# A change to a kernel

A Trainium2 kernel in raw Bass. Each change is traced through the code before it is run; then its result is given, and at the end why.

## The inputs

The reference program's inputs, by name, type and shape:

~~~text
L0_attn_x: float32 [8, 512, 256]
L0_attn_w_disp: float32 [256, 256]
L0_attn_b_disp: float32 [256]
L0_attn_w_val: float32 [256, 256]
L0_attn_b_val: float32 [256]
L0_attn_rel_pos_emb: float32 [32, 16]
L0_attn_w_state: float32 [16, 16]
L0_attn_b_state: float32 [16]
L0_attn_w_strain: float32 [16, 16]
L0_attn_b_strain: float32 [16]
L0_attn_w_state_i: float32 [16, 16]
L0_attn_w_state_j: float32 [16, 16]
L0_attn_w_pos: float32 [16, 16]
L0_attn_w_bond_out: float32 [16, 1]
L0_attn_b_bond_out: float32 [1]
L0_attn_w_damage: float32 [16, 16]
L0_attn_b_damage: float32 [16]
L0_attn_w_damage_out: float32 [16, 1]
L0_attn_b_damage_out: float32 [1]
L0_attn_w_cproj: float32 [256, 256]
L0_attn_b_cproj: float32 [256]
L0_ffn_gate_w: float32 [256, 64]
L0_ffn_gate_b: float32 [64]
L0_ffn_w1: float32 [64, 256, 1024]
L0_ffn_b1: float32 [64, 1024]
L0_ffn_w2: float32 [64, 1024, 256]
L0_ffn_b2: float32 [64, 256]
L1_attn_Wq: float32 [256, 256]
L1_attn_Wk: float32 [256, 256]
L1_attn_Wv: float32 [256, 256]
L1_attn_Wo: float32 [256, 256]
L1_attn_bo: float32 [256]
L1_attn_rel_emb: float32 [17]
L1_ffn_gate_W: float32 [256, 8]
L1_ffn_W1: float32 [8, 256, 128]
L1_ffn_b1: float32 [8, 128]
L1_ffn_W2: float32 [8, 128, 256]
L1_ffn_b2: float32 [8, 256]
L1_ffn_Ws1: float32 [256, 128]
L1_ffn_bs1: float32 [128]
L1_ffn_Ws2: float32 [128, 256]
L1_ffn_bs2: float32 [256]
L1_ffn_route_scale: float32 []
~~~

## The kernel

This version passes the check below. Parts that the changes do not touch are left out, as marked.

~~~python
from contextlib import ExitStack
import numpy as np
import concourse.bass as bass
from concourse import mybir
FP32 = mybir.dt.float32
BF16 = mybir.dt.bfloat16
U32 = mybir.dt.uint32
ALU = mybir.AluOpType
ACT = mybir.ActivationFunctionType
AX = mybir.AxisListType
P = 128
B, S, D = 8, 512, 256
TPB = S // P
DC = D // P
# ... lines 15 to 36 left out
def load_phase(core, x_dram, scratch):
    nc = core.nc
    with ExitStack() as ctx:
        x_in = core.semaphore("x_in")
        zeroed = core.semaphore("zeroed")
        spare_zeroed = core.semaphore("spare_zeroed")
        block = ctx.enter_context(nc.Block())
        @block.sync
        def _(sp):
            sp.dma_start(core.x[:, TPB:(B + 1) * TPB, :],
                         x_dram.rearrange("b (j p) d -> p (b j) d", p=P)).then_inc(x_in, 16)
            sp.wait_ge(spare_zeroed, 1)
            per = TPB
            for rows in scratch:
                view = rows.rearrange("(n p r) d -> n p r d", p=P, r=per)
                for m in range(rows.shape[0] // (P * per)):
                    sp.dma_start(view[m], core.x[:, (B + 1) * TPB:, :]).then_inc(core.cleared, 16)
                    core.clears += 1
            sp.wait_ge(x_in, 16)
        @block.gpsimd
        def _(pool):
            nc.gpsimd.memset(core.x[:, (B + 1) * TPB:, :], 0.0).then_inc(spare_zeroed, 1)
            nc.gpsimd.memset(core.x[:, 0:TPB, :], 0.0)
            nc.gpsimd.memset(core.ident[:, :], 0.0).then_inc(zeroed, 1)
            pool.wait_ge(zeroed, 1)
            nc.gpsimd.affine_select(out=core.ident[:, :], in_=core.ident[:, :], compare_op=ALU.not_equal,
                                    fill=1.0, base=0, pattern=[[-1, P]], channel_multiplier=1)
# ... lines 64 to 73 left out
class Norm:
    def __init__(self, core, ctx, name, xn_buffers=1, pad=0):
        nc = core.nc
        self.core, self.nc = core, nc
        sb = lambda n, s: ctx.enter_context(nc.sbuf_tensor(f"{name}_{n}", s, FP32))
        sem = lambda n: core.semaphore(f"{name}_{n}")
# ... lines 80 to 86 left out
        self.xn_t = [sb(f"xn_t{k}", [P, DC, pad + S]) for k in range(2)]
# ... lines 88 to 94 left out
    def dve_stats(self, i):
# ... lines 96 to 102 left out
        nc.vector.tensor_scalar(self.var_eps[:, :], self.mean_var[:, :, 1], EPS, None,
                                ALU.add).then_inc(self.var_ready, 1)
# ... lines 105 to 127 left out
    def dve_copy_t(self, i, k, guard=True, chunks=range(DC)):
# ... lines 129 to 132 left out
        for c in chunks:
            nc.vector.wait_ge(self.t_ready, i * DC + c + 1)
            nc.vector.tensor_copy(self.xn_t[k][:, c, self.pad:], self.tp[:, :]).then_inc(self.t_copied, 1)
    def wait_xn_t(self, eng, i):
        eng.wait_ge(self.t_copied, (i + 1) * DC)
def ffn1_phase(core, name, gate_w, w1, b1, w2, b2, ws1, bs1, ws2, bs2, route_scale):
# ... lines 139 to 144 left out
    with ctx:
        sb = lambda n, s, dt=FP32: ctx.enter_context(nc.sbuf_tensor(f"{name}_{n}", s, dt))
        ps = lambda n, s: ctx.enter_context(nc.psum_tensor(f"{name}_{n}", s, FP32))
        sem = lambda n: core.semaphore(f"{name}_{n}")
# ... lines 149 to 185 left out
        def _(sp):
            def load(dst, src, **kind):
                sp.dma_start(dst, src, **kind).then_inc(loaded, 16)
# ... lines 189 to 299 left out
        def _(dve):
            def gates(i, k):
# ... lines 302 to 324 left out
                nc.vector.tensor_tensor(gate[k][:, :, 0:E], part[0][:, :, :], part[1][:, :, :],
                                        ALU.add).then_inc(gate_ready, 1)
# ... lines 327 to 329 left out
            def add(i, k, n):
# ... lines 331 to 372 left out
def attn1_phase(core, name, parts_dram, wq, wk, wv, wo, bo, rel_emb):
    nc = core.nc
    NH = 16
# ... lines 376 to 388 left out
    TB = 2
# ... lines 390 to 393 left out
    with ctx:
        sb = lambda n, s, dt=FP32: ctx.enter_context(nc.sbuf_tensor(f"{name}_{n}", s, dt))
        ps = lambda n, s: ctx.enter_context(nc.psum_tensor(f"{name}_{n}", s, FP32))
        sem = lambda n: core.semaphore(f"{name}_{n}")
# ... lines 398 to 423 left out
        t_ps = [ps(f"t_ps{k}", [P, S]) for k in range(TB)]
# ... lines 425 to 453 left out
        out_ready = sem("out_ready")
# ... lines 455 to 510 left out
        def _(pe):
# ... lines 512 to 560 left out
            def values(i, k, m):
                t, h = divmod(m, NH)
                group, g = divmod(h, HG)
                wait_copied(i, m)
                if h == 0:
                    pe.wait_ge(o_copied, i * TPB + t + 1)
                for kb in range(t + 1):
                    last = nc.tensor.matmul(o_ps[g * VC:(g + 1) * VC, group * P:(group + 1) * P],
                                            v_sb[k][:, kb, h, :], prob_t[:, m % TR, kb * P:(kb + 1) * P],
                                            start=kb == 0, stop=kb == t)
                last.then_inc(pv_done, 1)
# ... lines 572 to 584 left out
            def output(n):
# ... lines 586 to 589 left out
                nc.tensor.matmul(misc[:, D:2 * D], ones[:, :], bo_sb[:, :], start=False,
                                 stop=True).then_inc(out_ready, 1)
# ... lines 592 to 641 left out
        def _(act):
            def empty(i, m):
# ... lines 644 to 646 left out
                nc.scalar.copy(prob_t[:, m % TR, 0:(t + 1) * P],
                               t_ps[m % TB][:, 0:(t + 1) * P]).then_inc(t_act, 1)
# ... lines 649 to 679 left out
        def _(dve):
# ... lines 681 to 709 left out
            def empty(i, m):
# ... lines 711 to 713 left out
                nc.vector.tensor_copy(prob_t[:, m % TR, 0:(t + 1) * P],
                                      t_ps[m % TB][:, 0:(t + 1) * P]).then_inc(t_dve, 1)
# ... lines 716 to 718 left out
            def divide(n):
# ... lines 720 to 723 left out
                nc.vector.tensor_tensor(ctx_sb[:, :].rearrange("p (h d) -> p h d", d=HD), o[:, :, 0:HD],
                                        inv[:, :, :].broadcast_to([P, NH, HD]), ALU.mult).then_inc(ctx_ready, 1)
# ... lines 726 to 728 left out
            def add_out(n, xt):
                dve.wait_ge(out_ready, n + 1)
                nc.vector.tensor_tensor(xt, misc[:, D:2 * D], xt, ALU.add).then_inc(out_added, 1)
# ... lines 732 to 795 left out
CAP = 128
class Sparse:
    def __init__(self, core, ctx, experts):
        nc = core.nc
        self.rows_in = nc.dram_tensor("rows_in", (experts * CAP, D), FP32, kind="Internal").ap()
        self.rows_out = nc.dram_tensor("rows_out", (experts * CAP, D), FP32, kind="Internal").ap()
def ffn0_phase(core, sparse, name, gate_w, gate_b, w1, b1, w2, b2):
# ... lines 803 to 805 left out
    R = 4
    NT = B * TPB
    NK = TPB * TOP
    ctx = ExitStack()
    with ctx:
        sb = lambda n, s, dt=FP32: ctx.enter_context(nc.sbuf_tensor(f"{name}_{n}", s, dt))
        sem = lambda n: core.semaphore(f"{name}_{n}")
# ... lines 813 to 819 left out
        def load_weights(sp, s, e):
            sp.dma_start(w1_sb[s][:, :, :], w1[e, :, :].rearrange("(c p) h -> p c h", p=P)).then_inc(w_loaded[s], 16)
            sp.dma_start(w2_sb[s][:, :, :], w2[e, :, :].rearrange("(c p) d -> p c d", p=P)).then_inc(w_loaded[s], 16)
            sp.dma_start(b2_sb[s][:, :], b2[bass.ds(e, 1), :].rearrange("o d -> (o d)").partition_broadcast(P)).then_inc(w_loaded[s], 16)
# ... lines 824 to 826 left out
def route(core, sparse, name, gate_w, gate_b, E, best, valid, place, load_weights, R):
    nc = core.nc
    NK = TPB * TOP
    NB = 4
    ctx = ExitStack()
    with ctx:
        sb = lambda n, s, dt=FP32: ctx.enter_context(nc.sbuf_tensor(f"{name}_{n}", s, dt))
        ps = lambda n, s: ctx.enter_context(nc.psum_tensor(f"{name}_{n}", s, FP32))
        sem = lambda n: core.semaphore(f"{name}_{n}")
# ... lines 836 to 840 left out
        before = sb("before", [P, P], BF16)
# ... lines 842 to 926 left out
        def _(dve):
# ... lines 928 to 935 left out
            def step(turn, k):
# ... lines 937 to 986 left out
                nc.vector.tensor_tensor(target[k][:, :, :], over[:, :, :], expert[:, :, :], ALU.add).then_inc(target_ready, 1)
# ... lines 988 to 992 left out
def experts(core, sparse, name, b1, E, H, R, w1_sb, w2_sb, b2_sb, w_loaded, load_weights):
# ... lines 994 to 997 left out
    with ctx:
        sb = lambda n, s, dt=FP32: ctx.enter_context(nc.sbuf_tensor(f"{name}_{n}", s, dt))
        ps = lambda n, s: ctx.enter_context(nc.psum_tensor(f"{name}_{n}", s, FP32))
        sem = lambda n: core.semaphore(f"{name}_{n}")
# ... lines 1002 to 1004 left out
        rows = [sb(f"rows{s}", [P, D]) for s in range(R)]
# ... lines 1006 to 1008 left out
        t_ps = ps("t_ps", [P, 512])
# ... lines 1010 to 1026 left out
        def _(sp):
            def load_rows(s, e):
                sp.dma_start(rows[s][:, :], sparse.rows_in[bass.ds(e * CAP, CAP), :]).then_inc(x_loaded[s], 16)
# ... lines 1030 to 1040 left out
        def _(pool):
            with pool.Fori(0, E // 2) as pair:
                for k in range(2):
# ... lines 1044 to 1046 left out
                    pool.dma_start(sparse.rows_out[bass.ds(e * CAP, CAP), :], y_sb[k][:, :]).then_inc(y_stored[k], 16)
# ... lines 1048 to 1117 left out
        def _(dve):
# ... lines 1119 to 1121 left out
            def prepare(e, k):
# ... lines 1123 to 1126 left out
                nc.vector.tensor_copy(rows_t[k][:, :, :],
                                      t_ps[:, 0:D].rearrange("p (c q) -> p c q", q=P)).then_inc(x_copied, 1)
            def finish(e, k, s, stored):
# ... lines 1130 to 1132 left out
                nc.vector.tensor_tensor(y_sb[k][:, :], y_ps[k][:, 0:D], b2_sb[s][:, :], ALU.add).then_inc(y_copied, 1)
# ... lines 1134 to 1147 left out
def combine(core, sparse, name, best, valid, place):
    nc = core.nc
    NK = TPB * TOP
    ctx = ExitStack()
    with ctx:
        sb = lambda n, s, dt=FP32: ctx.enter_context(nc.sbuf_tensor(f"{name}_{n}", s, dt))
        sem = lambda n: core.semaphore(f"{name}_{n}")
        shifted = sb("shifted", [P, B, TOP, TPB])
        total = sb("total", [P, B, 1, TPB])
        index = [sb(f"index{k}", [P, NK], U32) for k in range(2)]
# ... lines 1158 to 1171 left out
        def _(pool):
            with pool.Fori(0, B // 2) as pair:
                for k in range(2):
# ... lines 1175 to 1177 left out
                    for n in range(NK):
                        nc.gpsimd.indirect_dma_start(
                            out=back[k][:, n, :], out_offset=None, in_=sparse.rows_out,
                            in_offset=bass.IndirectOffsetOnAxis(ap=index[k][:, n:n + 1], axis=0),
                            bounds_check=sparse.rows_out.shape[0] - 1, oob_is_err=False).then_inc(gathered[k], 16)
        @block.vector
        def _(dve):
            def fetch(i, k):
                nc.vector.drain()
                nc.vector.tensor_copy(gate[k][:, :], shifted[:, i, :, :].rearrange("p r j -> p (r j)"))
                nc.vector.tensor_copy(index[k][:, :], place[:, i, :, :].rearrange("p r j -> p (r j)")).then_inc(index_ready, 1)
            def use(i, k, count):
                nc.vector.drain()
                dve.wait_ge(gathered[k], count)
                for r in range(TOP):
                    if r:
                        nc.vector.drain()
                    for j in range(TPB):
                        xt = core.tile(i + 1, j)
                        nc.vector.scalar_tensor_tensor(out=xt, in0=back[k][:, r * TPB + j, :],
                                                       scalar=gate[k][:, r * TPB + j:r * TPB + j + 1], in1=xt,
                                                       op0=ALU.mult, op1=ALU.add)
            nc.vector.tensor_tensor(shifted[:, :, :, :], best[:, :, :, :],
                                    best[:, :, 0:1, :].broadcast_to([P, B, TOP, TPB]), ALU.subtract).then_inc(shift_ready, 1)
            dve.wait_ge(exp_ready, 1)
            nc.vector.tensor_tensor(total[:, :, :, :], shifted[:, :, 0:1, :], shifted[:, :, 1:2, :], ALU.add)
            nc.vector.drain()
            nc.vector.tensor_tensor(total[:, :, :, :], total[:, :, :, :], shifted[:, :, 2:3, :], ALU.add)
# ... lines 1206 to 1208 left out
            nc.vector.tensor_tensor(shifted[:, :, :, :], shifted[:, :, :, :],
                                    total[:, :, :, :].broadcast_to([P, B, TOP, TPB]), ALU.mult)
# ... lines 1211 to 1217 left out
            with dve.Fori(0, B // 2 - 1) as pair:
                for k in range(2):
                    i = pair * 2 + k
                    use(i, k, (pair + 1) * (16 * NK))
                    fetch(i + 2, k)
# ... lines 1223 to 1229 stand in the diff
    BD = w_state.shape[0]
    NH = D // BD
    HH = P // BD
    HALF = NH // HH
    PAD = WIN
    DG = 4
    NQ = WIN // DG
    STEPS = HALF * NQ
    PG = P // HH
    GSTEPS = PG // DG
    GROUPS = STEPS // GSTEPS
    QROWS = P // DG
    SPAN = 2 * WIN
    NBLK = S // WIN
# ... lines 1244 to 1250 stand in the diff
    FIN = 4
    FIRST = 13
# ... lines 1253 to 1258 stand in the diff
    with ctx:
# ... lines 1260 to 1272 stand in the diff
        COLS = 5 * BD
        SM = COLS + 5 + WIN
        W_BOND, W_DAMAGE, B_STATE, B_STRAIN, B_DAMAGE, POS = range(COLS, COLS + 6)
        small = sb("small", [BD, SM])
        rel_t = sb("rel_t", [BD, WIN])
        w_pos_sb = sb("w_pos", [BD, BD])
        select = sb("select", [BD, HH, BD])
        small_rep = sb("small_rep", [P, SM])
        diag = sb("diag", [P, HH, BD])
# ... lines 1282 to 1288 stand in the diff
        token_b = sb("token_b", [P, 4, HALF])
        bond_act_b = sb("bond_act_b", [P, HALF])
        win = sb("win", [P, P])
# ... lines 1292 to 1294 left out
        band_before = sb("band_before", [P, WIN])
        col_bond = sb("col_bond", [P, 2 * DG - 1, HH])
        col_damage = sb("col_damage", [P, 2 * DG - 1, HH])
        early = sb("early", [P, WIN])
# ... lines 1299 to 1303 left out
        xn_t = [sb(f"xn_t{k}", [P, DC, PAD + S]) for k in range(NX)]
        xm_t = sb("xm_t", [P, DC, S])
        a_sb = [sb(f"a{h}", [P, PAD + S]) for h in range(HALF)]
# ... lines 1307 to 1312 stand in the diff
        top = sb("top", [P, TPB * NH, 1])
# ... lines 1314 to 1320 stand in the diff
        dmg_ps = ps("dmg_ps", [P, S])
        q_ps = [ps(f"q_ps{h}", [P, S]) for h in range(HALF)]
        tok_ps = ps("tok_ps", [P, S])
        t_ps = ps("t_ps", [P, 512])
# ... lines 1325 to 1331 left out
        pads_ready = sem("pads_ready")
# ... lines 1333 to 1373 left out
        w_copied_act = sem("w_copied_act")
        w_copied_dve = sem("w_copied_dve")
        out_ready = sem("out_ready")
        ctx_ready = sem("ctx_ready")
        ctx_turned = sem("ctx_turned")
        ctx_copied = sem("ctx_copied")
        proj_ready = sem("proj_ready")
# ... lines 1381 to 1386 stand in the diff
            return dg // GSTEPS * PG + dg % GSTEPS
        def places(x, d):
            first = x[:, d + 1:d + 1 + S]
            return bass.AP(tensor=first.tensor, offset=first.offset, ap=[first.ap[0], [GSTEPS, DG], [1, S]])
        def finishing(s, stage):
            x, now = divmod(s - FIRST, FIN)
# ... lines 1393 to 1400 stand in the diff
        def softmax_batch(s, q):
            i, now = divmod(s, STEPS)
            return i - 1 if now == q and i > 0 else None
        @block.sync
        def _(sp):
            def load(dst, src, **kind):
                sp.dma_start(dst, src, **kind).then_inc(loaded, 16)
            sp.dma_start(rel_t[:, :], rel_pos.rearrange("w d -> d w"),
                         allow_slow_non_contiguous=True).then_inc(rel_loaded, 16)
            sp.dma_start(w_pos_sb[:, :], w_pos).then_inc(rel_loaded, 16)
            for n, w in enumerate((w_state, w_state_i, w_state_j, w_strain, w_damage)):
                sp.dma_start(small[:, n * BD:(n + 1) * BD], w).then_inc(rel_loaded, 16)
            sp.dma_start(small[:, W_BOND:W_BOND + 1], w_bond).then_inc(rel_loaded, 16)
            sp.dma_start(small[:, W_DAMAGE:W_DAMAGE + 1], w_damage_out).then_inc(rel_loaded, 16)
            for n, b in enumerate((b_state, b_strain, b_damage)):
                sp.dma_start(small[:, B_STATE + n:B_STATE + n + 1],
                             b.rearrange("(d o) -> d o", o=1)).then_inc(rel_loaded, 16)
            sp.dma_start(w_disp_sb[:, :, :], w_disp.rearrange("(c p) n -> p c n", p=P)).then_inc(disp_loaded, 16)
            load(b_disp_sb[:, :], b_disp.rearrange("(h p) -> p h", p=P), allow_slow_non_contiguous=True)
            load(w_val_sb[:, :, :, :, :].rearrange("p c h r d -> p c (h r d)"), w_val.rearrange("(c p) n -> p c n", p=P))
            load(b_val_sb[:, :, :, :].rearrange("p h r d -> p (h r d)"), b_val.partition_broadcast(P))
# ... lines 1422 to 1425 left out
            def skew_weights(j):
# ... lines 1427 to 1429 left out
                for a in range(BPT):
                    row = TPB * NH * SPAN
                    rows = bass.AP(tensor=skew_dram.tensor, offset=a * WIN * row + 1,
                                   ap=[[row + 1, WIN], [SPAN, TPB * NH], [1, WIN]])
                    sp.dma_start(rows, bond[j % 2][a * WIN:(a + 1) * WIN, :, :, :].rearrange(
                        "p j h w -> p (j h) w")).then_inc(skew_stored, 16)
                if j:
# ... lines 1437 to 1445 stand in the diff
        def _(pool):
            nc.gpsimd.memset(diag[:, :, :], 1.0)
            nc.gpsimd.memset(win[:, :], 1.0)
            nc.gpsimd.memset(band_before[:, :], 1.0 / WIN)
# ... lines 1450 to 1453 left out
            nc.gpsimd.affine_select(out=diag[:, :, :], in_=diag[:, :, :], compare_op=ALU.is_ge, fill=0.0,
                                    base=0, pattern=[[-BD, HH], [0, BD]], channel_multiplier=1)
# ... lines 1456 to 1458 left out
            nc.gpsimd.affine_select(out=diag[:, :, :], in_=diag[:, :, :], compare_op=ALU.is_ge, fill=0.0,
                                    base=BD - 1, pattern=[[BD, HH], [0, BD]], channel_multiplier=-1).then_inc(diag_ready, 1)
            nc.gpsimd.affine_select(out=win[:, :], in_=win[:, :], compare_op=ALU.is_ge, fill=0.0,
                                    base=WIN - 1, pattern=[[-1, P]], channel_multiplier=1)
            nc.gpsimd.affine_select(out=band_before[:, :], in_=band_before[:, :], compare_op=ALU.is_ge, fill=0.0,
                                    base=WIN - 1 - P, pattern=[[-1, WIN]], channel_multiplier=1)
            nc.gpsimd.affine_select(out=early[:, :], in_=early[:, :], compare_op=ALU.is_ge, fill=MASKED,
                                    base=-(WIN - 1), pattern=[[1, WIN]], channel_multiplier=1)
# ... lines 1467 to 1477 left out
            def damage_chunk(n):
                i, q = divmod(n, STEPS)
                h, dg = divmod(q, NQ)
# ... lines 1481 to 1484 left out
                nc.gpsimd.tensor_tensor(dmg_buf[n % RING][:, :, :], places(c_sb[h], first_place(dg)),
                                        c_sb[h][:, PAD:].unsqueeze(1).broadcast_to([P, DG, S]),
                                        ALU.subtract).then_inc(dmg_pre, 1)
            def less_top(j):
                rows = bond[j % 2][:, :, :, :].rearrange("p j h w -> p (j h) w")
                pool.wait_ge(top_ready, j + 1)
                nc.gpsimd.tensor_tensor(rows, rows, top[:, :, :].broadcast_to([P, TPB * NH, WIN]),
                                        ALU.subtract).then_inc(soft_ready, 1)
            normalise(0)
            for k in range(NX):
                nc.gpsimd.memset(xn_t[k][:, :, 0:PAD], 0.0)
            for h in range(HALF):
# ... lines 1497 to 1503 stand in the diff
                i, q = divmod(s, STEPS)
                if s + 1 < CHUNKS:
                    damage_chunk(s + 1)
                j = softmax_batch(s, 3)
                if j is not None:
# ... lines 1509 to 1512 left out
        def _(pe):
            def columns(n, kind):
                i, q = divmod(n, STEPS)
                g, part = divmod(n, GSTEPS)
                if kind == 0:
# ... lines 1518 to 1521 left out
                else:
                    buf, bank, col = dmg_buf, dmg_ps, col_damage
# ... lines 1524 to 1530 left out
                last.then_inc((bond_used, dmg_used)[kind], 1)
# ... lines 1532 to 1535 left out
                                               core.ident[:, :])
                last.then_inc(logits_turned, 1)
            def turn_weights(m):
# ... lines 1539 to 1545 stand in the diff
                    bank = (t_ps, o_ps)[hp // 4]
                    last = nc.tensor.transpose(bank[:, hp % 4 * P:(hp % 4 + 1) * P],
                                               skewed[:, x, hp * P:(hp + 1) * P], core.ident[:, :])
                last.then_inc(w_turned, 1)
            def sums(m):
# ... lines 1551 to 1576 stand in the diff
                for c in range(DC):
                    last = nc.tensor.transpose(o_ps[:, D + c * P:D + (c + 1) * P], ctx_sb[:, c * P:(c + 1) * P],
                                               core.ident[:, :])
# ... lines 1580 to 1593 left out
            def turn_means(i, c):
                pe.wait_ge(tok_copied, i * NTP + XM + c)
                for j in range(TPB):
                    last = nc.tensor.matmul(tok_ps[:, j * P:(j + 1) * P], xn[:, j, c * P:(c + 1) * P],
                                            (band if j else band_first)[:, :], start=True, stop=j == 0)
                    if j:
                        last = nc.tensor.matmul(tok_ps[:, j * P:j * P + WIN], xn[:, j - 1, c * P:(c + 1) * P],
                                                band_before[:, :], start=False, stop=True)
                last.then_inc(tok_ready, 1)
            def make_q(i, h):
                if i:
                    pe.wait_ge(bond_pre, (i - 1) * STEPS + (h + 1) * NQ)
                pe.wait_ge(tok_copied, i * NTP + XM + DC)
                for c in range(DC):
                    nc.tensor.matmul(q_ps[h][:, :], token_w[:, c, h, TO_Q, :], xn_t[i % NX][:, c, PAD:],
# ... lines 1609 to 1613 left out
            def make_a(i, h):
                pe.wait_ge(tok_copied, i * NTP + (A0, A1)[h])
                for c in range(DC):
                    nc.tensor.matmul(tok_ps[:, :], token_w[:, c, h, TO_A, :], xn_t[i % NX][:, c, PAD:],
# ... lines 1618 to 1628 left out
            def token_weights():
# ... lines 1630 to 1642 left out
                nc.tensor.matmul(o_ps[:, 0:WIN], select[:, :, :].rearrange("k h d -> k (h d)"), small[:, POS:],
# ... lines 1644 to 1651 left out
                for h in range(HALF):
                    for c in range(DC):
                        n = h * DC + c
                        nc.tensor.matmul(token_ps[n][:, :], w_disp_t[:, h, c, :], inner[:, :, :, :].rearrange("p n h d -> p (n h d)"),
                                         start=True, stop=True).then_inc(token_w_ready, 1)
                pe.wait_ge(loaded, LOADED)
                for n, (m, x) in enumerate(((inner[:, 0, :, :], b_disp_sb), (state_mats[:, STATE_J, :, :], b_state2),
                                            (state_mats[:, STATE_I, :, :], b_state2), (inner[:, 3, :, :], b_disp_sb))):
                    last = nc.tensor.matmul(dmg_ps[:, n * HALF:(n + 1) * HALF], flat(m), x[:, :], start=True, stop=True)
# ... lines 1661 to 1664 left out
            nc.tensor.matmul(t_ps[0:BD, 0:WIN], w_pos_sb[:, :], rel_t[:, :], start=True, stop=True).then_inc(pos_ready, 1)
# ... lines 1666 to 1670 left out
            pe.wait_ge(token_w_dve, HALF)
            pe.wait_ge(token_w_act, HALF)
# ... lines 1673 to 1676 left out
            pe.wait_ge(pads_ready, 1)
            for s in range(LAST):
                i, q = divmod(s, STEPS)
                g = group_done(s, 3)
                if g is not None:
                    turn_logits(g)
                m = finishing(s, 0)
                if is_tile(m):
                    turn_weights(m)
# ... lines 1686 to 1699 stand in the diff
                    make_c(i, 1)
                if i < B and q == Q1_Q:
                    make_q(i, 1)
# ... lines 1703 to 1717 left out
        def _(act):
            def gelu_bond(n):
                buf = bond_buf[n % RING]
                act.wait_ge(bond_pre, n + 1)
                h = n % STEPS // NQ
                nc.scalar.activation(buf[:, :, :], buf[:, :, :], ACT.Gelu, bias=bond_act_b[:, h:h + 1]).then_inc(bond_act, 1)
            def gelu_damage(n):
                buf = dmg_buf[n % RING]
# ... lines 1726 to 1737 left out
            def copy_turned(m):
                act.wait_ge(w_turned, m + 1)
                if m:
                    act.wait_ge(out_ready, m)
                nc.scalar.copy(turned[:, 0:4, :], t_ps[:, :].rearrange("p (n t) -> p n t", t=P)).then_inc(w_copied_act, 1)
            def copy_token_w(c):
                for h in range(HALF):
# ... lines 1745 to 1771 left out
        def _(dve):
            def bond_chunk(n):
                i, q = divmod(n, STEPS)
                h, dg = divmod(q, NQ)
                if dg == 0:
                    nc.vector.drain()
                    dve.wait_ge(q_ready, i * HALF + h + 1)
# ... lines 1779 to 1786 left out
            def combine(g):
# ... lines 1788 to 1791 left out
                nc.vector.scalar_tensor_tensor(out=logits[:, :], in0=tanh[:, :], scalar=-5.0,
                                               in1=bond_ps[g % 2][:, :], op0=ALU.mult,
                                               op1=ALU.add).then_inc(combined, 1)
            def copy_logits(g):
                j, part = divmod(g, GROUPS)
                h, at = part // 2, slice(part % 2 * PG, (part % 2 + 1) * PG)
                turned_g = bond_ps[g % 2][:, :].rearrange("p (j d h) -> p j h d", j=TPB, d=PG)
                dst = bond[j % 2][:, :, h * HH:(h + 1) * HH, at]
                dve.wait_ge(logits_turned, g + 1)
                if part == 0 and j >= 2:
                    dve.wait_ge(skew_stored, (j - 1) * 16 * BPT)
                nc.vector.scalar_tensor_tensor(out=dst[:, 0, :, :], in0=turned_g[:, 0, :, :], scalar=bond_b[:, 0:1],
                                               in1=early[:, at].unsqueeze(1).broadcast_to([P, HH, PG]),
                                               op0=ALU.add, op1=ALU.add)
                nc.vector.tensor_scalar(dst[:, 1:, :, :], turned_g[:, 1:, :, :], bond_b[:, 0:1], None,
                                        ALU.add).then_inc(logits_copied, 1)
# ... lines 1808 to 1813 left out
            def inverse_sums(j):
                dve.wait_ge(exp_done, j + 1)
                nc.vector.tensor_reduce(inv_sum[j % 2][:, :, :].rearrange("p j h -> p (j h)"),
                                        bond[j % 2][:, :, :, :].rearrange("p j h w -> p (j h) w"), AX.X, ALU.add)
                nc.vector.drain()
                nc.vector.reciprocal(inv_sum[j % 2][:, :, :], inv_sum[j % 2][:, :, :])
            def copy_turned(m):
                dve.wait_ge(w_turned, m + 1)
                if m:
                    dve.wait_ge(out_ready, m)
                nc.vector.tensor_copy(turned[:, 4:8, :], o_ps[:, :].rearrange("p (n t) -> p n t", t=P)).then_inc(w_copied_dve, 1)
            def divide(m):
                j, x = divmod(m, TPB)
                if x == 0:
                    nc.vector.drain()
                dve.wait_ge(out_ready, m + 1)
                if m:
                    dve.wait_ge(ctx_turned, m)
                nc.vector.tensor_tensor(ctx_sb[:, :].rearrange("p (h d) -> p h d", d=BD),
# ... lines 1833 to 1850 stand in the diff
                    dve.wait_ge(proj_ready, m)
                nc.vector.tensor_copy(ctx_t[:, :, :], o_ps[:, D:2 * D].rearrange("p (c q) -> p c q", q=P)).then_inc(ctx_copied, 1)
            def add_projected(m):
                j, x = divmod(m, TPB)
                xt = core.tile(j + 1, x)
                dve.wait_ge(proj_ready, m + 1)
                nc.vector.tensor_tensor(xt, o_ps[:, 0:D], xt, ALU.add).then_inc(proj_added, 1)
            def copy_tokens(i, c):
                dve.wait_ge(tok_ready, i * NTP + XN + c + 1)
                nc.vector.tensor_copy(xn_t[i % NX][:, c, PAD:], tok_ps[:, :]).then_inc(tok_copied, 1)
            def copy_means(i, c):
                dve.wait_ge(tok_ready, i * NTP + XM + c + 1)
                if i:
                    dve.wait_ge(q_ready, i * HALF)
                nc.vector.tensor_copy(xm_t[:, c, :], tok_ps[:, :]).then_inc(tok_copied, 1)
            def copy_a(i, h):
                dve.wait_ge(tok_ready, i * NTP + (A0, A1)[h] + 1)
                nc.vector.tensor_scalar(a_sb[h][:, PAD:], tok_ps[:, :], token_b[:, 0, h:h + 1], None,
                                        ALU.add).then_inc(tok_copied, 1)
            def copy_c(i, h):
                dve.wait_ge(tok_ready, i * NTP + (C0, C1)[h] + 1)
                if i:
                    dve.wait_ge(dmg_pre, (i - 1) * STEPS + (h + 1) * NQ)
                nc.vector.tensor_scalar(c_sb[h][:, PAD:], tok_ps[:, :], token_b[:, 3, h:h + 1], None,
                                        ALU.add).then_inc(tok_copied, 1)
            def bn_stats(first, end):
                for i in range(first, end):
                    for j in range(TPB):
                        nc.vector.bn_stats(stats[:, i * TPB + j, :], core.tile(i + 1, j))
            def variances(first, end):
                nc.vector.drain()
                for t in range(first * TPB, end * TPB):
                    nc.vector.bn_aggr(mean_var[:, t, :], stats[:, t, :])
                nc.vector.drain()
                nc.vector.tensor_scalar(std[:, first * TPB:end * TPB], mean_var[:, first * TPB:end * TPB, 1], EPS, None,
                                        ALU.add).then_inc(var_ready, 1)
            def inverse_std(first, end, count):
                dve.wait_ge(std_ready, count)
                nc.vector.reciprocal(rstd[:, first * TPB:end * TPB], std[:, first * TPB:end * TPB]).then_inc(rstd_ready, 1)
            bn_stats(0, 1)
            variances(0, 1)
            nc.vector.tensor_copy(select[:, :, :], core.ident[0:BD, 0:BD].unsqueeze(1).broadcast_to([BD, HH, BD]))
# ... lines 1893 to 1899 left out
            for n in range(5):
                dst = state_mats[:, n, :, :] if n <= STATE_J else inner[:, 0 if n == STRAIN else 3, :, :]
                last = nc.vector.tensor_tensor(dst, diag[:, :, :], small_rep[:, n * BD:(n + 1) * BD].unsqueeze(1).broadcast_to([P, HH, BD]),
# ... lines 1903 to 1905 left out
            nc.vector.tensor_copy(small[:, POS:], t_ps[0:BD, 0:WIN]).then_inc(pos_copied, 1)
            nc.vector.tensor_copy(b_state2[:, :], small_rep[:, B_STATE:B_STATE + 1].broadcast_to([P, HALF]))
# ... lines 1908 to 1911 left out
            nc.vector.tensor_copy(w_disp_t[:, :, :, :].rearrange("p h c k -> p (h c k)"), bond_ps[0][:, :]).then_inc(disp_t_copied, 1)
            copy_tokens(0, 1)
            dve.wait_ge(rep_ready, 2)
            nc.vector.tensor_copy(small_rep[:, POS:], o_ps[:, 0:WIN]).then_inc(rep_copied, 1)
# ... lines 1916 to 1921 left out
            nc.vector.tensor_scalar(inv_count[:, :], inv_count[:, :], float(WIN), None, ALU.min)
            nc.vector.scalar_tensor_tensor(out=band[:, :], in0=win[:, :], scalar=1.0 / WIN, in1=core.ident[:, :],
# ... lines 1924 to 1930 left out
            for h in range(HALF):
                n = h * DC
                dve.wait_ge(token_w_ready, n + 1)
                nc.vector.tensor_copy(token_w[:, 0, h, 0:4, :].rearrange("p n k -> p (n k)"), token_ps[n][:, :])
                nc.vector.tensor_scalar(token_w[:, 0, h, TO_Q, :], token_ps[n][:, TO_A * P:(TO_A + 1) * P], -1.0, None,
                                        ALU.mult).then_inc(token_w_dve, 1)
# ... lines 1937 to 1942 stand in the diff
            for c in range(DC):
                copy_means(0, c)
            nc.vector.drain()
            nc.vector.scalar_tensor_tensor(out=bond_act_b[:, :], in0=token_b[:, 1, :], scalar=small_rep[:, B_STRAIN:B_STRAIN + 1],
                                           in1=token_b[:, 2, :], op0=ALU.add, op1=ALU.add)
# ... lines 1948 to 1952 left out
            dve.wait_ge(pads_ready, 1)
            bond_chunk(0)
            for s in range(LAST):
                i, q = divmod(s, STEPS)
                if s + 1 < CHUNKS:
                    bond_chunk(s + 1)
                m = finishing(s, 0)
                if is_tile(m):
                    copy_turned(m)
# ... lines 1962 to 1969 stand in the diff
                m = finishing(s, 3)
                if is_tile(m):
                    add_projected(m)
                g = group_done(s, 2)
                if g is not None:
                    combine(g)
# ... lines 1976 to 1981 stand in the diff
                    copy_c(i, 1)
                if i + 1 < B:
                    if q in (XN_Q, XN_Q + 1):
# ... lines 1985 to 1992 left out
                if j is not None:
                    find_top(j)
                j = softmax_batch(s, 7)
                if j is not None:
# ... lines 1997 to 2002 left out
                    inverse_std(1, B, 2)
def macaron(nc, t, out, phases="f0 a0 f0 f1 a1 f1"):
    with ExitStack() as ctx:
# ... lines 2006 to 2013 stand in the diff
                ffn0_phase(core, sparse, f"f0_{n}", *[t["L0_ffn_" + s] for s in
                           ("gate_w", "gate_b", "w1", "b1", "w2", "b2")])
            if ph == "f1":
# ... lines 2017 to 2023 stand in the diff
            if ph == "a1":
                attn1_phase(core, f"a1_{n}", parts, *[t["L1_attn_" + s] for s in
# ... lines 2026 to 2029 left out
_L0_ATTN = ("x", "w_disp", "b_disp", "w_val", "b_val", "rel_pos_emb", "w_state", "b_state", "w_strain", "b_strain",
# ... lines 2031 to 2035 left out
_INS = [part + n for part, names in (("L0_attn_", _L0_ATTN), ("L0_ffn_", _L0_FFN), ("L1_attn_", _L1_ATTN),
                                     ("L1_ffn_", _L1_FFN)) for n in names]
def kernel(**inputs):
# ... lines 2039 to 2044 left out
    for name in _INS:
# ... lines 2046 to 2048 left out
        tensors[name] = nc.dram_tensor(f"in_{name}_dram", a.shape, _mybir.dt.from_np(a.dtype),
                                       kind="ExternalInput").ap()
    x = inputs["L0_attn_x"]
    out = nc.dram_tensor("out_0_dram", tuple(x.shape), _mybir.dt.float32, kind="ExternalOutput").ap()
# ... lines 2053 to 2055 left out
~~~

## The check

Each version is built for the chip and then run in the instruction-level simulator with its race detector on. The run must end, and the outputs must be finite and agree with the reference within bounds. A version can fail by a data race, a semaphore race, a deadlock, NaN or inf, wrong values, a read of memory that it has not written, or a refusal by the build. The simulator fills memory that was never written with NaN and refuses most reads of bytes that still belong to an earlier tile.

## Change 1, to the kernel above

~~~diff
--- before.py
+++ after.py
@@ -1223,7 +1223,7 @@
             for k in range(2):
                 use(B - 2 + k, k, (B // 2) * (16 * NK))
 WIN = 32
-def attn0_phase(core, name, skew_dram, w_disp, b_disp, w_val, b_val, rel_pos, w_state, b_state, w_strain,
+def attn0_phase(core, name, skew_dram, val_dram, w_disp, b_disp, w_val, b_val, rel_pos, w_state, b_state, w_strain,
                 b_strain, w_state_i, w_state_j, w_pos, w_bond, b_bond, w_damage, b_damage,
                 w_damage_out, b_damage_out, w_cproj, b_cproj):
     nc = core.nc
@@ -1244,7 +1244,7 @@
     BPT = P // WIN
     HP = NH // 2
     RING = 3
-    NX = 3
+    NX = 2
     CHUNKS = B * STEPS
     ALL_GROUPS = B * GROUPS
     FINISHES = B * TPB
@@ -1253,6 +1253,7 @@
     LAST = CHUNKS + FIRST + TPB * FIN
     NTP = 8
     XN, XM, A0, C0, A1, C1 = 0, 2, 4, 5, 6, 7
+    V_Q = (3, 7)
     XN_Q, XM_Q, Q0_Q, A0_Q, C0_Q = 7, 9, 11, 12, 13
     A1_Q, C1_Q, Q1_Q = 1, 2, 3
     ctx = ExitStack()
@@ -1260,13 +1261,13 @@
         sb = lambda n, s, dt=FP32: ctx.enter_context(nc.sbuf_tensor(f"{name}_{n}", s, dt))
         ps = lambda n, s: ctx.enter_context(nc.psum_tensor(f"{name}_{n}", s, FP32))
         sem = lambda n: core.semaphore(f"{name}_{n}")
-        w_disp_sb = sb("w_disp", [P, DC, D])
         w_val_sb = sb("w_val", [P, DC, HP, 2, BD])
         w_out_sb = sb("w_out", [P, DC, D])
         b_out_sb = sb("b_out", [1, D])
         ones = sb("ones", [1, P])
         b_disp_sb = sb("b_disp", [P, HALF])
         b_val_sb = sb("b_val", [P, HP, 2, BD])
+        b_val_r = sb("b_val_r", [P, 2, HP, BD])
         bond_b = sb("bond_b", [P, 1])
         damage_b = sb("damage_b", [P, 1])
         STATE, STATE_I, STATE_J, STRAIN, DAMAGE = range(5)
@@ -1282,7 +1283,6 @@
         state_mats = sb("state_mats", [P, 3, HH, BD])
         inner = sb("inner", [P, 4, HH, BD])
         state_t = sb("state_t", [P, P])
-        w_disp_t = sb("w_disp_t", [P, HALF, DC, P])
         TO_A, TO_A_MEAN, TO_Q_MEAN, TO_C, TO_Q = range(5)
         token_w = sb("token_w", [P, DC, HALF, 5, P])
         b_state2 = sb("b_state2", [P, HALF])
@@ -1307,6 +1307,8 @@
         c_sb = [sb(f"c{h}", [P, PAD + S]) for h in range(HALF)]
         bond_buf = [sb(f"bond_buf{k}", [P, DG, S]) for k in range(RING)]
         dmg_buf = [sb(f"dmg_buf{k}", [P, DG, S]) for k in range(RING)]
+        w_disp_sb = dmg_buf[2][:, 0, :].rearrange("p (c n) -> p c n", c=DC)
+        w_disp_t = dmg_buf[2][:, 1, :].rearrange("p (h c k) -> p h c k", h=HALF, c=DC)
         tanh = sb("tanh", [P, S])
         logits = sb("logits", [P, S])
         bond = [sb(f"bond{k}", [P, TPB, NH, WIN]) for k in range(2)]
@@ -1314,7 +1316,8 @@
         inv_sum = [sb(f"inv_sum{k}", [P, TPB, NH]) for k in range(2)]
         skewed = sb("skewed", [P, TPB, NH * SPAN])
         turned = sb("turned", [P, HP, P])
-        vals = sb("vals", [P, NBLK, HP, 2, BD])
+        val_rows = sb("val_rows", [P, TPB, 2, HP * BD])
+        vals = sb("vals", [P, NBLK, 2, HP * BD])
         ctx_sb = sb("ctx", [P, D])
         ctx_t = sb("ctx_t", [P, DC, P])
         bond_ps = [ps(f"bond_ps{n}", [P, S]) for n in range(2)]
@@ -1381,6 +1384,8 @@
         proj_added = sem("proj_added")
         val_ready = sem("val_ready")
         val_copied = sem("val_copied")
+        val_stored = sem("val_stored")
+        val_loaded = [sem(f"val_loaded{x}") for x in range(TPB)]
         token_ps = (q_ps[0], q_ps[1], t_ps, o_ps)
         block = ctx.enter_context(nc.Block())
         def first_place(dg):
@@ -1393,8 +1398,11 @@
             return x - TPB if s >= FIRST and now == stage else None
         def is_tile(m):
             return m is not None and 0 <= m < FINISHES
-        def is_values(m):
-            return m is not None and m + TPB < FINISHES
+        def turns_before(s):
+            return min(max((s - FIRST - 1) // FIN + 1 - TPB, 0), FINISHES)
+        def values_before(s):
+            i, q = divmod(s, STEPS)
+            return min(2 * i + sum(v < q for v in V_Q), 2 * B)
         def group_done(s, lag):
             g, rest = divmod(s - lag + 1, GSTEPS)
             return g - 1 if rest == 0 and 0 < g <= ALL_GROUPS else None
@@ -1437,9 +1445,35 @@
                     sp.wait_ge(w_turned, j * TPB)
                 sp.wait_ge(skew_stored, (j + 1) * 16 * BPT)
                 sp.dma_start(skewed[:, :, :].rearrange("p j s -> p (j s)"), skew_dram).then_inc(skew_loaded, 16)
+            def store_values(i):
+                sp.wait_ge(val_copied, 2 * (i + 1))
+                if i:
+                    for x in range(TPB):
+                        sp.wait_ge(val_loaded[x], i * 32)
+                sp.dma_start(val_dram[S:, :].rearrange("(x p) n -> p x n", p=P),
+                             val_rows[:, :, :, :].rearrange("p x r n -> p x (r n)")).then_inc(val_stored, 16)
+            def load_values(i, x):
+                sp.wait_ge(val_stored, (i + 1) * 16)
+                if i:
+                    sp.wait_ge(out_ready, (i - 1) * TPB + x + 1)
+                else:
+                    sp.wait_ge(pads_ready, 1)
+                for r in range(2):
+                    first = val_dram[S - WIN + x * P:, r * HP * BD:]
+                    blocks = bass.AP(tensor=first.tensor, offset=first.offset, ap=[[D, SPAN], [WIN * D, BPT], [1, HP * BD]])
+                    sp.dma_start(vals[r * SPAN:(r + 1) * SPAN, x * BPT:(x + 1) * BPT, r, :], blocks).then_inc(val_loaded[x], 16)
             sp.wait_ge(core.cleared, 16 * core.clears)
+            store_values(0)
+            load_values(0, 0)
+            load_values(0, 1)
             for j in range(B):
                 skew_weights(j)
+                load_values(j, 2)
+                load_values(j, 3)
+                if j + 1 < B:
+                    store_values(j + 1)
+                    load_values(j + 1, 0)
+                    load_values(j + 1, 1)
         REL_LOADED = 16 * 12
         LOADED = 16 * 7
         @block.gpsimd
@@ -1497,7 +1531,7 @@
                 nc.gpsimd.memset(a_sb[h][:, 0:PAD], 0.0)
                 nc.gpsimd.memset(c_sb[h][:, 0:PAD], 0.0)
             nc.gpsimd.memset(ones[:, :], 1.0)
-            nc.gpsimd.memset(vals[:, :, :, :, :], 0.0).then_inc(pads_ready, 1)
+            nc.gpsimd.memset(vals[:, :, :, :], 0.0).then_inc(pads_ready, 1)
             pool.wait_ge(pads_ready, 1)
             damage_chunk(0)
             for s in range(LAST):
@@ -1539,7 +1573,9 @@
                 j, x = divmod(m, TPB)
                 if x == 0:
                     pe.wait_ge(skew_loaded, (j + 1) * 16)
-                pe.wait_ge(val_copied, min(m + TPB, FINISHES))
+                before = values_before(FIRST + (m + TPB) * FIN)
+                if before:
+                    pe.wait_ge(val_copied, before)
                 if m:
                     pe.wait_ge(proj_added, m)
                 for hp in range(HP):
@@ -1551,26 +1587,29 @@
                 x = m % TPB
                 pe.wait_ge(w_copied_act, m + 1)
                 pe.wait_ge(w_copied_dve, m + 1)
+                pe.wait_ge(val_loaded[x], (m // TPB + 1) * 32)
                 for hp in range(HP):
                     for a in range(BPT):
                         last = nc.tensor.matmul(o_ps[a * WIN:(a + 1) * WIN, hp * 2 * BD:(hp + 1) * 2 * BD],
                                                 turned[:, hp, a * WIN:(a + 1) * WIN],
-                                                vals[:, x * BPT + a, hp, :, :].rearrange("p r d -> p (r d)"),
+                                                vals[:, x * BPT + a, :, hp * BD:(hp + 1) * BD],
                                                 start=True, stop=True)
                 last.then_inc(out_ready, 1)
-            def values(v):
-                i, x = divmod(v, TPB)
-                if x == 0:
+            def values(s, i, pair):
+                if pair == 0:
                     pe.wait_ge(tok_copied, i * NTP + XN + DC)
-                if v == 0:
+                if i == 0 and pair == 0:
                     pe.wait_ge(loaded, LOADED)
-                for a in range(BPT):
-                    at = (BPT * x + a) * WIN
+                if i or pair:
+                    pe.wait_ge(val_copied, 2 * i + pair)
+                if turns_before(s):
+                    pe.wait_ge(w_copied_act, turns_before(s))
+                for j in range(2):
+                    at = PAD + (2 * pair + j) * P
                     for c in range(DC):
-                        for r in range(2):
-                            last = nc.tensor.matmul(t_ps[r * SPAN:(r + 1) * SPAN, a * P:(a + 1) * P],
-                                                    xn_t[i % NX][:, c, at:at + SPAN], w_val_sb[:, c, :, r, :],
-                                                    start=c == 0, stop=c == DC - 1)
+                        last = nc.tensor.matmul(t_ps[:, j * D:(j + 1) * D], xn_t[i % NX][:, c, at:at + P],
+                                                w_val_sb[:, c, :, :, :].rearrange("p h r d -> p r h d"),
+                                                start=c == 0, stop=c == DC - 1)
                 last.then_inc(val_ready, 1)
             def turn_ctx(m):
                 pe.wait_ge(ctx_ready, m + 1)
@@ -1686,14 +1725,14 @@
                 m = finishing(s, 1)
                 if is_tile(m):
                     sums(m)
-                if is_values(m):
-                    values(m + TPB)
                 m = finishing(s, 2)
                 if is_tile(m):
                     turn_ctx(m)
                 m = finishing(s, 3)
                 if is_tile(m):
                     project(m)
+                if i < B and q in V_Q:
+                    values(s, i, V_Q.index(q))
                 if i < B and q == A1_Q:
                     make_a(i, 1)
                 if i < B and q == C1_Q:
@@ -1833,18 +1872,15 @@
                                         o_ps[:, 0:D].rearrange("p (h d) -> p h d", d=BD),
                                         inv_sum[j % 2][:, x, :].unsqueeze(2).broadcast_to([P, NH, BD]),
                                         ALU.mult).then_inc(ctx_ready, 1)
-            def copy_values(v):
-                x = v % TPB
-                dve.wait_ge(val_ready, v + 1)
-                if v >= TPB:
-                    dve.wait_ge(out_ready, v - TPB + 1)
-                for r in range(2):
-                    rows = slice(r * SPAN, (r + 1) * SPAN)
-                    last = nc.vector.tensor_tensor(
-                        vals[rows, BPT * x:BPT * (x + 1), :, r, :],
-                        t_ps[rows, :].rearrange("p (a h d) -> p a h d", a=BPT, d=BD),
-                        b_val_sb[rows, :, r, :].unsqueeze(1).broadcast_to([SPAN, BPT, HP, BD]), ALU.add)
-                last.then_inc(val_copied, 1)
+            def copy_values(i, pair):
+                dve.wait_ge(val_ready, 2 * i + pair + 1)
+                if i:
+                    dve.wait_ge(val_stored, i * 16)
+                nc.vector.tensor_tensor(
+                    val_rows[:, 2 * pair:2 * pair + 2, :, :].rearrange("p j r n -> p j (r n)"),
+                    t_ps[:, :].rearrange("p (j n) -> p j n", j=2),
+                    b_val_r[:, :, :, :].rearrange("p r h d -> p (r h d)").unsqueeze(1).broadcast_to([P, 2, D]),
+                    ALU.add).then_inc(val_copied, 1)
             def copy_ctx(m):
                 dve.wait_ge(ctx_turned, m + 1)
                 if m:
@@ -1937,6 +1973,7 @@
             nc.vector.tensor_scalar(col_bond[:, DG - 1, :], diag[:, :, 0], small_rep[:, W_BOND:W_BOND + 1], None, ALU.mult)
             nc.vector.tensor_scalar(col_damage[:, DG - 1, :], diag[:, :, 0], small_rep[:, W_DAMAGE:W_DAMAGE + 1], None, ALU.mult)
             dve.wait_ge(token_b_ready, 1)
+            nc.vector.tensor_copy(b_val_r[:, :, :, :], b_val_sb[:, :, :, :].rearrange("p h r d -> p r h d"))
             nc.vector.tensor_copy(token_b[:, :, :].rearrange("p n h -> p (n h)"), dmg_ps[:, 0:4 * HALF])
             nc.vector.tensor_scalar(damage_b[:, :], damage_b[:, :], 0.5, None, ALU.mult)
             nc.vector.tensor_scalar(bond_b[:, :], bond_b[:, :], -5.0, None, ALU.add)
@@ -1962,8 +1999,6 @@
                 m = finishing(s, 1)
                 if is_tile(m):
                     divide(m)
-                if is_values(m):
-                    copy_values(m + TPB)
                 m = finishing(s, 2)
                 if is_tile(m):
                     copy_ctx(m)
@@ -1976,6 +2011,8 @@
                 g = group_done(s, 3)
                 if g is not None:
                     copy_logits(g)
+                if i < B and q in V_Q:
+                    copy_values(i, V_Q.index(q))
                 if i < B and q == A1_Q:
                     copy_a(i, 1)
                 if i < B and q == C1_Q:
@@ -2006,8 +2043,9 @@
         core = Core(nc, ctx)
         sparse = Sparse(core, ctx, t["L0_ffn_w1"].shape[0])
         skew = nc.dram_tensor("skew", (P, TPB * (D // 16) * 2 * WIN), FP32, kind="Internal").ap()
+        val_rows = nc.dram_tensor("val_rows", (2 * S, D), FP32, kind="Internal").ap()
         parts = nc.dram_tensor("parts", (2, 3, D, S), BF16, kind="Internal").ap()
-        load_phase(core, t["L0_attn_x"], (sparse.rows_in, skew.rearrange("p (r d) -> (p r) d", d=D)))
+        load_phase(core, t["L0_attn_x"], (sparse.rows_in, skew.rearrange("p (r d) -> (p r) d", d=D), val_rows))
         for n, ph in enumerate(phases.split()):
             core.free_semaphores()
             if ph == "f0":
@@ -2017,7 +2055,7 @@
                 ffn1_phase(core, f"f1_{n}", *[t["L1_ffn_" + s] for s in
                            ("gate_W", "W1", "b1", "W2", "b2", "Ws1", "bs1", "Ws2", "bs2", "route_scale")])
             if ph == "a0":
-                attn0_phase(core, f"a0_{n}", skew, *[t["L0_attn_" + s] for s in
+                attn0_phase(core, f"a0_{n}", skew, val_rows, *[t["L0_attn_" + s] for s in
                             ("w_disp", "b_disp", "w_val", "b_val", "rel_pos_emb", "w_state", "b_state", "w_strain",
                              "b_strain", "w_state_i", "w_state_j", "w_pos", "w_bond_out", "b_bond_out", "w_damage",
                              "b_damage", "w_damage_out", "b_damage_out", "w_cproj", "b_cproj")])
~~~

### Trace

1. Hunks in order.
   - `attn0_phase` gains `val_dram`.
   - `NX` goes from 3 to 2 (`xn_t` slots), and `V_Q = (3, 7)` is added.
   - `w_disp_sb` and `w_disp_t` become views of `dmg_buf[2]` rows 0 and 1.
   - `b_val_r` and `val_rows` are added, and `vals` becomes `[P, NBLK, 2, HP*BD]`.
   - Semaphores `val_stored` and `val_loaded[0..3]` are added.
   - Helpers `turns_before` and `values_before` are added, and `is_values` goes.
   - SP gains `store_values` and `load_values`.
   - Pool's memset of `vals` is reshaped.
   - PE `turn_weights`, `sums` and `values` change (`t_ps`, `o_ps`).
   - DVE `copy_values` changes and a copy into `b_val_r` is added; both loops move their value calls.
   - `macaron` adds DRAM `val_rows` (1024, 256) and clears it.

2. Constants: the skew width gives NH=16, BD=16, HP=8, BPT=4, STEPS=16, CHUNKS=128 and FINISHES=32. Space per partition: 2048+2048+4352 bytes go, and 4096+1024 come. SBUF shrinks. The views fit: 512 = 2*256 and 512 = 2*2*128.

3. Can `damage_chunk(2)` overwrite `dmg_buf[2]` while `w_disp_t` is still needed? Pool's chunks read `c_sb`, which `copy_c(0, 0)` writes from `make_c`. That matmul uses `token_w`, and PE passes `pe.wait_ge(token_w_dve, HALF)` and `token_w_act` first. Those copies follow every token matmul that reads `w_disp_t`. The `w_disp_sb` transposes precede the copy that makes `w_disp_t`. Pool's own wait for `c_sb` stands in lines left out (1481 to 1484). That wait must already order the `c_sb` read, so the same chain orders the new alias on the printed lines.

4. Do two `xn_t` slots suffice? `copy_tokens(i+1, c)` runs at s=16i+7 and 16i+8 and overwrites the slot of batch i-1. The last visible readers of that slot are `make_q(i-1, 1)` at 16(i-1)+3 and `values` at 16(i-1)+7. The copy waits for `tok_ready` of batch i+1, which PE raises later in its queue. The Trainium skill's TensorE page says matmuls start and complete in program order, so those reads are over. The slot is free.

5. Value matmul. For pair 1, j=1, `at` is 32+3*128=416 and ends at 544, exactly PAD+S. Output is `t_ps[:, 256:512]`, one bank, with 256 columns in r,h,d order. The moving operand has three free dimensions, [16,2],[32,8],[1,16], which fits the 4-D operand form. The flat output against a multidimensional moving operand was also the old form with `w_val_sb[:, c, :, r, :]`. The j=0 group is finished before j=1's start clears the bank's bits, and data stay. Legal and correct.

6. `t_ps` is shared by weight turns and values. Turn m is at s=29+4m (q=13, 1, 5, 9) and values at q=3, 7, so never the same s.
   - First trip: s=3 gives `turns_before` = max(-3+1-4, 0) = 0. Setup reads are closed by `token_w_act`.
   - s=35: (21//4)+1-4 = 2, turns m=0 (29) and m=1 (33). PE waits `w_copied_act` >= 2, so ACT has read them.
   - Turn 0 at s=29: i=1, q=13, `values_before` = 4, so `val_copied` >= 4.
   - Last turn at s=153: min(18+..., 16) = 16.

   Consecutive pairs wait `val_copied` 2i+pair. No engine can meet another on this bank.

7. `copy_values`: output, `t_ps` view and broadcast bias are all [P,2,256], with one PSUM input. `b_val_r` is copied after `token_b_ready`. PE passes `pe.wait_ge(loaded, LOADED)` before the bias matmuls preceding that signal (the increment itself is in lines left out), and 7 loads at 16 include `b_val_sb`. The printed `nc.vector.drain()` after `copy_means` separates the copy from its much later reads. Before overwriting `val_rows`, DVE waits `val_stored` >= i*16, so the previous store has landed.

8. DRAM traffic. `store_values` writes rows 512 to 1023 and requires `val_copied` 2(i+1), which are both pairs. It also waits every `val_loaded[x]` >= i*32, so the loads of batch i-1 have finished reading. `load_values` starts at row 480+128x, plus 32a, plus w up to 63; the maximum is 480+384+96+63 = 1023. In bounds. Block a covers the same tokens as the former `at = (BPT*x+a)*WIN`. Rows 480 to 511 are zeroed by `load_phase` (1024/512 = 2 DMAs), awaited through `core.cleared`.

   Could zero instead of the bias on those rows change values? Only tile 0's positions before the sequence read them, and `early` fills exactly those with `MASKED`, so their weight should vanish.

9. `vals` writes land in partitions 64r to 64r+63, column group r; the other half keeps the memset zero. `sums` reads `[128, 2, 16]` giving 32 columns in r,d order, as `o_ps` had. Reload of tile x waits `out_ready` >= (i-1)*4+x+1, hence PE's reads are over; batch 0 waits `pads_ready`. PE waits `val_loaded[x]` >= 32 per batch, the sum of two DMAs at 16. Batch j+1's increments cannot begin before `sums` of batch j has completed, so that full count cannot be met by a later DMA. The DMA page's warning about two in-flight DMAs on one semaphore concerns partial counts; here the whole total is awaited.

10. Does SP's order close a cycle? For j=0, `store_values(0)` waits for s=7, loads 0 and 1 follow, then `skew_weights(0)`, needed by s=29. `load_values(0, 2)` and `(0, 3)` need only `pads_ready` and the store. `store_values(1)` needs `val_copied` 4, s=23. `load_values(1, 0)` needs `out_ready` 1 (s=30) and `(1, 1)` needs 2 (s=34). Neither sum needs a later SP command, since tiles 0 to 3 of batch 0 are already queued.

    Middle j: `load_values(j, 3)` needs `out_ready` 4j, at s=16j+26, before turn 4j at 16j+29. DVE at s=16i+3 waits for store i-1. That store follows `skew_weights(i-2)`, needed by turn 4(i-2) at 16i-3 anyway, so it is behind nothing later. `copy_logits` of batch j+3, near 16j+54, needs stores of batch j+1, and SP is past `load_values(j+1, 1)` by 16j+34. For j=7 only the two loads remain. No cycle appears.

11. Names: DRAM `val_rows` differs from the SBUF tensor prefixed with the phase name. Five more semaphores join a pool whose total is not printed; the removed code returns none. Per-phase freeing remains through `core.free_semaphores()`.

12. Weighing: no fault was found. The riskiest accesses are the alias of `dmg_buf[2]`, closed by the token-weight waits through `make_c`, and the DRAM overwrite, closed by `sp.wait_ge(val_loaded[x], i * 32)`. Residual doubt lies in omitted lines and the semaphore count. The forecast is a pass.

Verdict before the run: it passes the check (chance of passing: 83 in 100).

### Result

The version passed the check. It also gave the right result on a Trainium2 chip.

## Why change 1 passed

A near version failed with a semaphore race:

~~~text
SemaphoreRace: PE (I-6465) waits for semaphore $160 a0_1_val_loaded >= 864, which can be met by SP (I-2626) (incremented it to 848), SP (I-2627) (incremented it to 864) and also by SP (I-2626) (incremented it to 848), SP (I-2627) (incremented it to 864), SP (I-2630) (incremented it to 880), SP (I-2631) (incremented it to 896), SP (I-2642) (incremented it to 960): on hardware the wait may pass after either.
~~~

From that version to this one:

~~~diff
--- before.py
+++ after.py
@@ -1386,5 +1386,5 @@
         val_copied = sem("val_copied")
         val_stored = sem("val_stored")
-        val_loaded = sem("val_loaded")
+        val_loaded = [sem(f"val_loaded{x}") for x in range(TPB)]
         token_ps = (q_ps[0], q_ps[1], t_ps, o_ps)
         block = ctx.enter_context(nc.Block())
@@ -1449,5 +1449,6 @@
                 sp.wait_ge(val_copied, 2 * (i + 1))
                 if i:
-                    sp.wait_ge(val_loaded, i * TPB * 32)
+                    for x in range(TPB):
+                        sp.wait_ge(val_loaded[x], i * 32)
                 sp.dma_start(val_dram[S:, :].rearrange("(x p) n -> p x n", p=P),
                              val_rows[:, :, :, :].rearrange("p x r n -> p x (r n)")).then_inc(val_stored, 16)
@@ -1461,5 +1462,5 @@
                     first = val_dram[S - WIN + x * P:, r * HP * BD:]
                     blocks = bass.AP(tensor=first.tensor, offset=first.offset, ap=[[D, SPAN], [WIN * D, BPT], [1, HP * BD]])
-                    sp.dma_start(vals[r * SPAN:(r + 1) * SPAN, x * BPT:(x + 1) * BPT, r, :], blocks).then_inc(val_loaded, 16)
+                    sp.dma_start(vals[r * SPAN:(r + 1) * SPAN, x * BPT:(x + 1) * BPT, r, :], blocks).then_inc(val_loaded[x], 16)
             sp.wait_ge(core.cleared, 16 * core.clears)
             store_values(0)
@@ -1587,5 +1588,5 @@
                 pe.wait_ge(w_copied_act, m + 1)
                 pe.wait_ge(w_copied_dve, m + 1)
-                pe.wait_ge(val_loaded, (m + 1) * 32)
+                pe.wait_ge(val_loaded[x], (m // TPB + 1) * 32)
                 for hp in range(HP):
                     for a in range(BPT):
~~~

The easiest place to break is the hand-over from the value loads to `sums`. `load_values(j, 2)` and `load_values(j, 3)` are issued back to back with no wait on the first load's completion, so their DMAs can be in flight together. The DMA page gives the rule: completion is not FIFO per issuing engine, and early completions of a later DMA can fill a count on a shared semaphore.

The near version counted all tiles on one `val_loaded`, with `pe.wait_ge(val_loaded, (m + 1) * 32)`. The message's 864 is 27 * 32, so m = 26: batch 6, x = 2. SP I-2626 and I-2627 (848, 864) are likely that tile's two loads, and I-2630 and I-2631 (880, 896) likely tile 27's. Later increments could therefore meet PE's wait.

Now PE waits `val_loaded[x]` for `(m // TPB + 1) * 32`, which is 224 on `val_loaded[2]` for m = 26. Only fourteen DMAs of 16 can have been issued on it by then. The next load of that tile first passes `sp.wait_ge(out_ready, (i - 1) * TPB + x + 1)`, that is 27, which the sums of tile 26 raise. The two halves `r` still share one semaphore, but their whole total is awaited.

The trace in hindsight. The forecast was right. Step 9 decided it: full per-tile counts, with `out_ready` holding the next load of that tile back. One sentence of step 6 names the wrong semaphore: `t_ps` is `token_ps[2]`, which DVE copies (`n = h * DC`), so its setup read is closed by `pe.wait_ge(token_w_dve, HALF)` and not by `token_w_act`; PE passes both waits, so the step's conclusion stands. Step 3 rested on left-out waits for `c_sb` and said so; step 11 could not count the semaphore pool. The pass settles, for the simulator, that build space and semaphores suffice, that the `dmg_buf[2]` alias is ordered, that SP's order has no deadlock, and that zeros in place of the bias in the masked rows of step 8 stay within the bounds. The chip run gave the right result as well; it does not by itself show that every ordering holds.

To carry over. When several DMA loads that may be in flight together feed separate consumers, check that each awaited count can be filled only by the loads it stands for, and that the next load on that semaphore is ordered after the consumer's wait or after the completion of the loads which that wait counts.
